# A change to a kernel

A Trainium2 kernel in raw Bass. Each change is traced through the code before it is run; then its result is given, and at the end why.

## The inputs

The reference program's inputs, by name, type and shape:

~~~text
x: float32 [32, 32, 512]
cond_128: float32 [32, 128]
fside_S_0: float32 [32]
L0_cond_weight: float32 [32, 8, 9]
L0_cond_c_weight: float32 [32, 128]
L0_ffn_w_gate: float32 [8, 170, 64]
L0_ffn_w_up: float32 [8, 170, 64]
L0_ffn_w_down: float32 [8, 64, 170]
L1_cond_W0: float32 [128, 128]
L1_cond_b0: float32 [128]
L1_cond_W1: float32 [128, 128]
L1_cond_b1: float32 [128]
L1_cond_W2: float32 [128, 8]
L1_cond_b2: float32 [8]
L1_cond_weight: float32 [8, 32, 32, 1]
L1_cond_bias_k: float32 [8, 32]
L1_ffn_gate_w: float32 [32, 512]
L1_ffn_expert_w: float32 [32, 512, 512]
L1_ffn_expert_b: float32 [32, 512]
~~~

## The kernel

This version passes the check below. Parts that the changes do not touch are left out, as marked.

~~~python
import concourse.bass as bass
from concourse import mybir
from contextlib import ExitStack
F32 = mybir.dt.float32
F32R = mybir.dt.float32r
BF16 = mybir.dt.bfloat16
I32 = mybir.dt.int32
U32 = mybir.dt.uint32
ALU = mybir.AluOpType
ACT = mybir.ActivationFunctionType
AX = mybir.AxisListType
P = 128
NB, CH, D = 32, 32, 512
TOK = NB * CH
NT = TOK // P
NPT = P // CH
R = D // P
TAPS = 9
QW = P + 2
OCT = 8
IN8, HID8, OUT8 = D // OCT, 170, D // OCT
OB = P // OCT
HC = -(-HID8 // OB)
HALF = TOK // 2
TPH = NT // 2
BW = HC * IN8
KC = 8
E = 32
DC = D // P
U = 8
NW = 2 * U
# ... lines 32 to 37 stand in the diff
PADROW = 1 << 20
NA, QUAD, PAIR = 16, P // 4, P // 2
# ... lines 40 to 66 left out
C_ONE = C_THR + CHUNKS
# ... lines 68 to 77 left out
def split(ap, group):
    out, at = [], 0
    for _, w in GROUPS[group]:
# ... lines 81 to 83 left out
def build_adaln_ffn(nc, a):
    ctx = ExitStack()
    with ctx:
# ... lines 87 to 95 left out
        def region(size):
            at = cur[0]
# ... lines 98 to 100 left out
        def put(name, shape, dt, at):
            return nc.alloc_sbuf_tensor_at(name, shape, dt, offset=at)
# ... lines 103 to 110 left out
            def put(self, name, shape, dt):
                n = 4 if dt != BF16 else 2
                for s in shape[1:]:
                    n *= s
                t = put(name, shape, dt, self.at)
                self.at += -(-n // 32) * 32
                assert self.at <= self.end, name
                return t
        MB = R * HC * P * 4
        YB = R * TOK * 4
        r_w = region(EARLY * DC * D * 4)
        r_m = region(2 * MB)
        mg = put("mg", [P, R, HC, P], F32R, r_m)
        mu = put("mu", [P, R, HC, P], F32R, r_m + MB)
        r_y = region(2 * YB)
        y0hi = put("y0hi", [P, R, TOK], F32R, r_y)
        y0lo = put("y0lo", [P, R, TOK], F32R, r_y + YB)
        r_h = region(2 * HC * HALF * 4)
        hhi = put("hhi", [P, HC, HALF], F32R, r_h)
        hlo = put("hlo", [P, HC, HALF], F32R, r_h + HC * HALF * 4)
        md = own("md", [P, HC, D], F32R)
        acc = own("acc", [P, NT, D], F32)
        r_t = region(4 * D * 4)
        stmp = put("stmp", [P, 2, D], F32, r_t)
        htmp = put("htmp", [P, 2, D], F32, r_t + 2 * D * 4)
        combT = put("combT", [P, 2, P], F32, r_t)
        r_yr = region(2 * D * 4)
# ... lines 138 to 154 stand in the diff
        perm, wrep, bkr = split(mix[:], "mix")
        perm = perm.bitcast(BF16).rearrange("p (k o) -> p k o", k=OCT)
# ... lines 157 to 162 stand in the diff
        yg = [ex.put(f"yg{i}", [P, D], F32) for i in range(FIRST)]
        xT = [ex.put(f"xT{i}", [P, DC, P], F32) for i in range(2)]
        res = [ex.put(f"res{i}", [P, D], F32) for i in range(U - 1)]
# ... lines 166 to 169 left out
        before = ex.put("before", [E, XMAX], F32)
# ... lines 171 to 177 left out
        parts = put("parts", [P, NT, 2, D], F32, r_w)
# ... lines 179 to 187 left out
        attx = own("attx", [P, NT, KC], F32)
        aggb = own("aggb", [P, NT], F32)
        small = own("small", [P, 46], F32)
        att, sm, wsc, thr, nthr, sud, gap_th, sidf, mx, keyc, cols = (
            small[:, at:at + w] for at, w in ((0, KC), (8, 4), (12, 3), (15, 3), (18, 3), (21, 1), (22, 2), (24, 2), (26, 8), (34, 1), (35, 8)))
        att, sm, keyc, cols = att[0:NB], sm[0:NB], keyc[0:E], cols[0:E]
# ... lines 194 to 204 left out
        at_rank_row = own("at_rank_row", [P, E], F32)
        at_rank, rank_row = at_rank_row[0:E], at_rank_row[:]
# ... lines 207 to 215 stand in the diff
        XT, RS = bank[0:2], bank[2:4]
        COMBT = (BT, BY)
        def logit_bank(j):
            return DN[0] if j == TPH - 1 else G[0]
        def position_bank(j):
            return DN[0] if j in (TPH - 2, TPH - 1) else (UU[0] if j < TPH else G[0])
        def sem(name):
            return ctx.enter_context(nc.semaphore(name))
# ... lines 224 to 241 stand in the diff
        y_mm, y_done, yt_mm, yt_done, lg_mm = (sem(s) for s in ("y_mm", "y_done", "yt_mm", "yt_done", "lg_mm"))
        y_stored = [sem(f"y_stored{i}") for i in range(2)]
        gap_done, th_done, choice_done, pos_mm, pos_done, slots_done, combt_done, eb_mm, acc2_done = (
            sem(s) for s in ("gap_done", "th_done", "choice_done", "pos_mm", "pos_done", "slots_done", "combt_done", "eb_mm", "acc2_done"))
        recs_out = sem("recs_out")
        combt_mm, amat_done = sem("combt_mm"), sem("amat_done")
        cnt_mm, more_done, incl_mm, before_done, list_mm, todo_done = (
            sem(s) for s in ("cnt_mm", "more_done", "incl_mm", "before_done", "list_mm", "todo_done"))
        recs_in = [sem(f"recs_in{g}") for g in range(len(RECS))]
        hist_mm, rank_done, order_mm, order_done, offset_done = (sem(s) for s in ("hist_mm", "rank_done", "order_mm", "order_done", "offset_done"))
        further_in = [sem(f"further_in{u}") for u in range(XU)]
        yg_in = [sem(f"yg_in{b}") for b in range(U)]
        res_out = [sem(f"res_out{b}") for b in range(U)]
        part_in = [sem(f"part_in{j}") for j in range(NT)]
        pool_steps = sem("pool_steps")
        xt_mm, xt_done, r_mm, res_done = (sem(s) for s in ("xt_mm", "xt_done", "r_mm", "res_done"))
# ... lines 258 to 264 stand in the diff
        ones = cf[:, C_ONE:C_ONE + P]
        def recs_group(t):
# ... lines 267 to 284 stand in the diff
            sp.dma_start(slots.rearrange("(c p e) w -> p c (e w)", p=P, e=E),
                         a["pads"].unsqueeze(1).to_broadcast([P, CHUNKS + 1, 4 * E])).then_inc(pads_in, 16)
            def load_w(r):
                b = buffer(r)
                e = sp.value_load(order[0:1, r:r + 1], min_val=0, max_val=E - 1)
                if r >= NA:
                    sp.wait_ge(w_in[b], 16)
                    sp.wait_ge(r_mm, released(b))
                sp.dma_start(wbuf[b][:], a["w"][bass.ds(e, 1)].rearrange("a p c d -> p (a c) d")).then_inc(w_in[b], 16)
            def load_recs(g):
                t0, t1 = RECS[g - 1] if g else 0, RECS[g]
                for p0, w, r, pos in TILES[t0]:
                    sp.dma_start(recs[p0:p0 + w, t0:t1], slots_v[pos:pos + w, r:r + t1 - t0]).then_inc(recs_in[g], 16)
            def store_y(j):
                sp.wait_ge(y_done, j + 1)
                sp.dma_start(y_tab[P * j:P * (j + 1)], yv[:, j % 2]).then_inc(y_stored[j % 2], 16)
# ... lines 301 to 306 stand in the diff
                        load_w(r)
                    sp.wait_ge(u_mm, 2 * HC)
                    sp.wait_ge(g_mm, 2 * HC)
                    sp.wait_ge(recs_out, 2 * TPH * 16)
# ... lines 311 to 328 left out
            with sp.If(bodies > 0):
                with sp.Fori(1, bodies + 1) as g:
                    for u in range(XU):
# ... lines 332 to 334 left out
                        sp.wait_ge(res_out[u], g * 16 + 16 * (len(range(u, TS, U)) - 1))
                        load_further(r, c, u)
                        sp.wait_ge(r_mm, g * XU + (TS + u - 2 * XU + 1))
                        sp.dma_start(wbuf[u][:], a["w"][bass.ds(e, 1)].rearrange("a p c d -> p (a c) d")).then_inc(w_in[u], 16)
            for b in range(U):
                static = len(range(b, TS, U))
                sp.wait_ge(res_out[b], bodies * 16 + 16 * static if b < XU else 16 * static)
            for j in range(NT):
# ... lines 343 to 348 stand in the diff
                pool.wait_ge(slots_done, j + 1)
                for k in range(2):
                    pool.indirect_dma_start(out=slots, out_offset=bass.IndirectOffsetOnAxis(ap=sid[:, j, k:k + 1], axis=0),
                                            in_=rec[:, j, k], in_offset=None).then_inc(recs_out, 16)
            last_early, last_token, last_row = pool.to_reg(HALF - 1), pool.to_reg(TOK - 1), pool.to_reg(2 * TOK - 1)
            def gather(n, b, slot, first=False):
# ... lines 355 to 398 left out
                        scatter(g * XU + (TS + u - XU), u, TS + u)
        @block.scalar
# ... lines 401 to 446 stand in the diff
                    act.wait_ge(h_done, n - 1)
                nc.scalar.activation(stmp[:, n % 2], G[n % 2][:], ACT.Silu, scale=wsc[:, 0:1]).then_inc(silu_done, 1)
            def hid_hi(n):
                act.wait_ge(h_done, n + 1)
                nc.scalar.activation(hhi[:, n % HC], htmp[:, n % 2], ACT.Copy).then_inc(hhi_done, 1)
            def y_evac(j):
                act.wait_ge(y_mm, j + 1)
                if j == 0:
                    act.wait_ge(y0lo_done, NT)
# ... lines 456 to 459 left out
            def yt_evac(j):
# ... lines 461 to 463 left out
                nc.scalar.activation(yT[:].rearrange("p c t -> p (c t)"), BT[:], ACT.Copy).then_inc(yt_done, 1)
            def combt_evac(half):
                act.wait_ge(combt_mm, half + 1)
                if half == 0:
                    act.wait_ge(hlo_done, 2 * HC)
                nc.scalar.activation(combT[:, half], COMBT[half][:, 0:P], ACT.Copy).then_inc(combt_done, 1)
# ... lines 470 to 484 stand in the diff
                        if c == 1:
                            yt_evac(TPH - 1)
# ... lines 487 to 526 left out
        def _(dve):
            chain = [0]
            def link(*results):
                for ins in results:
# ... lines 531 to 562 stand in the diff
                nc.vector.tensor_tensor(bd[:, t].rearrange("p (b o) -> p b o", b=NPT),
# ... lines 564 to 604 stand in the diff
                if n >= 2:
                    dve.wait_ge(hhi_done, n - 1)
                    dve.wait_ge(hlo_done, n - 1)
                nc.vector.tensor_tensor(htmp[:, n % 2], UU[n % 2][:], stmp[:, n % 2], ALU.mult).then_inc(h_done, 1)
            def hid_lo(n):
                dve.wait_ge(hhi_done, n + 1)
                nc.vector.tensor_tensor(hlo[:, n % HC], htmp[:, n % 2], hhi[:, n % HC].bitcast(F32), ALU.subtract).then_inc(hlo_done, 1)
# ... lines 612 to 671 left out
            for half in range(2):
                for c in range(HC):
                    n = half * HC + c
                    if half == 1:
# ... lines 676 to 687 left out
                        if c == 7:
                            place(1)
# ... lines 690 to 700 stand in the diff
                    if t >= 2:
                        choose(j - 2)
# ... lines 703 to 758 left out
            link(nc.vector.tensor_scalar(junk[0:1, 0:XMAX // XU], cf[0:1, C_IO:C_IO + XMAX:XU], lst[:, 4 * XMAX:4 * XMAX + 1], 0.0, ALU.is_lt, ALU.add,
                                         accum_out=lg[0:1, 0:1]))
# ... lines 761 to 772 left out
            for j in range(NT):
                dve.wait_ge(part_in[j], 16)
                link(nc.vector.tensor_tensor(acc[:, j], acc[:, j], parts[:, j, 0], ALU.add))
                nc.vector.tensor_tensor(acc[:, j], acc[:, j], parts[:, j, 1], ALU.add).then_inc(sum_done, 1)
# ... lines 777 to 869 stand in the diff
                    pe.wait_ge(y_done, j)
                mm(BY[:], bd[:, j], acc[:, j], start=True, stop=True).then_inc(y_mm, 1)
# ... lines 872 to 898 left out
            def bias(half):
# ... lines 900 to 918 left out
            def across(t, n, b, half_, bank_):
# ... lines 920 to 957 left out
            def down(j):
# ... lines 959 to 970 left out
                for c in range(HC):
# ... lines 972 to 974 left out
                    for part, h in enumerate((hhi, hlo)):
                        v = mm(DN[j % 2][:], h[:, c, P * t:P * (t + 1)], md[:, c], start=(c == 0 and part == 0), stop=(c == HC - 1 and part == 1))
                    if c == HC - 1:
                        v.then_inc(d_mm, 1)
# ... lines 979 to 999 stand in the diff
            positions(NT - 2)
# ... lines 1001 to 1061 left out
def layouts(i):
# ... lines 1063 to 1068 left out
    xp = np.zeros((4, R, per, NB, QW), f)
# ... lines 1070 to 1075 left out
    wc = np.zeros((R, per, 3, 4, R, per), f)
# ... lines 1077 to 1082 left out
    out["wc"] = np.tile(wc.reshape(CH, 3, P), (4, 1, 1))
# ... lines 1084 to 1089 left out
    base = np.zeros((P, 3, BW), f)
# ... lines 1091 to 1099 left out
    o["b01"] = np.stack([i["L1_cond_b0"], i["L1_cond_b1"]], 1)
    o["w0"], o["w1"], o["w2"] = i["L1_cond_W0"], i["L1_cond_W1"], i["L1_cond_W2"]
    o["wrep"] = np.tile(i["L1_cond_weight"][..., 0].transpose(2, 1, 0), (NPT, 1, 1))
    o["bkr"] = np.tile(i["L1_cond_bias_k"].T, (NPT, 1))
    o["gwt"] = i["L1_ffn_gate_w"].T.reshape(DC, P, E).transpose(1, 0, 2)
    out["w"] = i["L1_ffn_expert_w"].reshape(E, D, DC, P).transpose(0, 3, 2, 1)
# ... lines 1106 to 1114 stand in the diff
    for n in range(1, OCT):
        S[0, n, n] = S[n, 0, n] = 1
        S[n, n, 0] = -1
# ... lines 1118 to 1121 left out
    perm = np.zeros((OCT, OB, OCT, OCT, OB), f)
# ... lines 1123 to 1145 left out
    for group, parts in GROUPS.items():
# ... lines 1147 to 1163 left out
~~~

## The check

Each version is built for the chip and then run in the instruction-level simulator with its race detector on. The run must end, and the outputs must be finite and agree with the reference within bounds. A version can fail by a data race, a semaphore race, a deadlock, NaN or inf, wrong values, a read of memory that it has not written, or a refusal by the build. The simulator fills memory that was never written with NaN and refuses most reads of bytes that still belong to an earlier tile. The race detector takes semaphore waits and drains, with what follows from them, as order. Queue order serves between TensorE's matmuls and transposes, except in the row-tile case below; on another engine it does not order a compute instruction's write after an earlier compute instruction's read, whatever the distance. It also counts as data races, when nothing orders them, two engines on one PSUM bank and 32-partition quadrant, reads included; two matmuls from different row tiles of one tiling mode into one bank and quadrant; and two Pool instructions in which different Q7 cores both read or both write the same 16 partitions, the cores being counted from each operand's start partition. A wait on an engine's compute instruction covers its earlier compute instructions. Most reads of SBUF or PSUM bytes last written under another tensor's name are refused, padding included.

## Change 1, to the kernel above

~~~diff
--- before.py
+++ after.py
@@ -32,6 +32,9 @@
 EARLY, MIDDLE, SOON = 3, 9, 12
 LAG = 5
 XU = 2
+FILLS = 10
+CUT = 6
+FIRST_TILES = (2, 3, 0, 1, 4, 5, 6, 7)
 CHUNKS = TOK // P
 XMAX = 32
 assert 2 * TOK // P + E // 2 <= XMAX
@@ -138,17 +141,18 @@
         yv = put("yv", [P, 2, D], F32, r_yr)
         yT = own("yT", [P, DC, P], F32)
         su = Cursor(r_h, 2 * HC * HALF * 4)
-        xp = su.put("xp", [P, NB, QW], F32)
-        base = su.put("base", [P, 3, BW], F32)
-        wc = su.put("wc", [P, 3, P], F32)
+        xp_first = su.put("xp_first", [P, NB // 2, QW], F32)
         nets = su.put("nets", [P, NETS], F32)
-        cbt = su.put("cbt", [P, NB], F32)
-        sel = su.put("sel", [NB, NT, P], F32)
+        sel = su.put("sel", [NB, P + NT * KC], F32)
+        att_by_tile = su.put("att_by_tile", [NB, NT, KC], F32)
+        att_raw = su.put("att_raw", [NB, KC], F32)
         cond, cwt, w0s, w1s, w2s, b01, rows = split(nets[:], "nets")
         h1, h2 = (su.put(n, [P, NB], F32) for n in ("h1", "h2"))
         asum = su.put("asum", [P, 3], F32)
+        base = put("base", [P, 3, BW], F32, r_h + 2 * HC * HALF * 4 - 3 * BW * 4)
+        assert su.at <= r_h + 2 * HC * HALF * 4 - 3 * BW * 4
         low = put("low", [P, BW], F32, r_t)
-        mag = put("mag", [P, BW], F32, r_t + 2 * D * 4)
+        fill = put("fill", [P, 512], BF16, r_t + 2 * D * 4)
         sw = Cursor(r_w, EARLY * DC * D * 4)
         tern = sw.put("tern", [P, 3, BW], BF16)
         mix = sw.put("mix", [P, MIX], F32)
@@ -157,6 +161,12 @@
         wrep = wrep.rearrange("p (o k) -> p o k", k=KC)
         prod = sw.put("prod", [P, CH, KC], F32)
         aggt = sw.put("aggt", [P, CH], F32)
+        wc = sw.put("wc", [P, 3, P], F32)
+        xp_second = sw.put("xp_second", [P, NB // 2, QW], F32)
+        xps = (xp_first, xp_second)
+        mag = sw.put("mag", [P, BW], F32)
+        low_rest = sw.put("low_rest", [P, BW], F32)
+        cbt = sw.put("cbt", [P, NB], F32)
         convs = put("convs", [P, 2, NPT, P], F32, r_yr)
         ex = Cursor(r_w, EARLY * DC * D * 4 + 2 * MB + 2 * YB)
         wbuf = [ex.put(f"wbuf{b}", [P, DC, D], F32) for b in range(MIDDLE)]
@@ -207,9 +217,12 @@
         below = own("below", [E, E], F32)
         order = own("order", [1, E], I32)
         bank = [ctx.enter_context(nc.psum_tensor(f"bank{i}", [P, 512], F32)) for i in range(8)]
-        CONV = bank[0:2]
-        PG, PU = bank[2:4], bank[5:7]
+        CONV = bank
+        ACROSS = {2: bank[4], 3: bank[7], 0: bank[5], 1: bank[6], 4: bank[4], 5: bank[5], 6: bank[6], 7: bank[7]}
+        PG, PU = bank[5:7], bank[2:4]
         PD = (bank[4], bank[7])
+        NETS_BANK, SCALE_BANK = bank[4], bank[7]
+        SCALES = (SCALE_BANK[:, NB:NB + 1], SCALE_BANK[:, NB + 1:NB + 2], NETS_BANK[:, 0:1])
         G, UU, DN = bank[0:2], bank[2:4], bank[5:7]
         BY, BT = bank[4], bank[7]
         EBB = DN + [BT, BY]
@@ -224,18 +237,21 @@
         wc_in, cf_in, nets_in, mix_in, sel_in, kept_in, eb_in = (
             sem(s) for s in ("wc_in", "cf_in", "nets_in", "mix_in", "sel_in", "kept_in", "eb_in"))
         base_in = [sem(f"base_in{m}") for m in range(3)]
-        XPG = (0, 1, 2, 4, 8)
-        xp_in = [sem(f"xp_in{g}") for g in range(len(XPG) - 1)]
+        xp_in = [sem(f"xp_in{half}") for half in range(2)]
+        perm_in = sem("perm_in")
+        fill_set, cbt_done = sem("fill_set"), sem("cbt_done")
         acc_in = sem("acc_in")
         pads_in = sem("pads_in")
         w_in = [sem(f"w_in{b}") for b in range(NW)]
         dve_chain = sem("dve_chain")
         ctx_mm = sem("ctx_mm")
         h1_mm, h1_done, h2_mm, h2_done = (sem(s) for s in ("h1_mm", "h1_done", "h2_mm", "h2_done"))
-        att_mm, att_max, att_exp, att_done = (sem(s) for s in ("att_mm", "att_max", "att_exp", "att_done"))
+        att_mm, att_out, att_max, att_exp, att_done = (sem(s) for s in ("att_mm", "att_out", "att_max", "att_exp", "att_done"))
         attx_mm, attx_done, mix_done = (sem(s) for s in ("attx_mm", "attx_done", "mix_done"))
-        asum_done, scale_mm, thr_done, tern_done = (sem(s) for s in ("asum_done", "scale_mm", "thr_done", "tern_done"))
-        pg_mm, pg_done, pu_mm, pu_done, pd_mm, pd_done = (sem(s) for s in ("pg_mm", "pg_done", "pu_mm", "pu_done", "pd_mm", "pd_done"))
+        asum_done, scale_mm, thr_done, tern_done, low_done, tern_rest = (
+            sem(s) for s in ("asum_done", "scale_mm", "thr_done", "tern_done", "low_done", "tern_rest"))
+        pg_mm, pg_done, pu_mm, pd_mm = (sem(s) for s in ("pg_mm", "pg_done", "pu_mm", "pd_mm"))
+        pu_even, pu_odd, pu_rest, pd_low, pd_high = (sem(s) for s in ("pu_even", "pu_odd", "pu_rest", "pd_low", "pd_high"))
         conv_mm, convs_done, across_mm, y0hi_done, y0lo_done = (sem(s) for s in ("conv_mm", "convs_done", "across_mm", "y0hi_done", "y0lo_done"))
         g_mm, u_mm, silu_done, h_done, hhi_done, hlo_done = (sem(s) for s in ("g_mm", "u_mm", "silu_done", "h_done", "hhi_done", "hlo_done"))
         d_mm, acc_done = sem("d_mm"), sem("acc_done")
@@ -258,7 +274,12 @@
         sum_done, out_done = sem("sum_done"), sem("out_done")
         def by_token(y0, g):
             return y0[:, :, P * g:P * (g + 1)].rearrange("p r (m o) -> p r m o", o=CH // 4)
-        from_across = BT[:].rearrange("p (m r o) -> p r m o", r=R, o=CH // 4)
+        def from_across(t):
+            return ACROSS[t][:].rearrange("p (m r o) -> p r m o", r=R, o=CH // 4)
+        def chunks(c0, c1):
+            return lambda of: of.rearrange("p (r c o) -> p r c o", r=R, o=OB)[:, :, c0:c1]
+        def in_bank(b, c0, c1):
+            return b[:, 0:R * (c1 - c0) * OB].rearrange("p (r c o) -> p r c o", r=R, o=OB)
         ident = cf[:, C_ID:C_ID + P]
         iota = cf[:, C_IO:C_IO + E]
         bmask = cf[:, C_MK:C_MK + NPT]
@@ -267,18 +288,27 @@
             g = next(i for i, end in enumerate(RECS) if t < end)
             return recs_in[g], 16 * len(TILES[t])
         block = ctx.enter_context(nc.Block())
-        BESIDE_TABLES = {0: ("across", 1), 2: ("across", 2), 3: ("conv", 2), 4: ("across", 3), 6: ("across", 4), 7: ("conv", 3),
-                         8: ("across", 5), 10: ("across", 6), 12: ("across", 7)}
+        MIXED = {4: (0,), 5: (1,), 6: (2, 3), 7: (4,), 9: (5,), 10: (6, 7)}
+        def beside(c):
+            first, second = [], []
+            if c < 4:
+                first += [("gate", 2 * c), ("up", 2 * c)]
+                second += [("gate", 2 * c + 1), ("up", 2 * c + 1)]
+            if 2 <= c < 6:
+                first += [("down", 2 * c - 4)]
+                second += [("down", 2 * c - 3)]
+            return first, second
         @block.sync
         def _(sp):
+            sp.dma_start(base[:, 0], a["base"][:, 0]).then_inc(base_in[0], 16)
+            sp.dma_start(mix[:, 0:OCT * P // 2], a["mix"][:, 0:OCT * P // 2]).then_inc(perm_in, 16)
             sp.dma_start(wc[:], a["wc"]).then_inc(wc_in, 16)
-            for n, (g0, g1) in enumerate(zip(XPG, XPG[1:])):
-                sp.dma_start(xp[:, NPT * g0:NPT * g1], a["xp"][:, NPT * g0:NPT * g1]).then_inc(xp_in[n], 16)
-                if n == 0:
-                    for m in range(3):
-                        sp.dma_start(base[:, m], a["base"][:, m]).then_inc(base_in[m], 16)
-                    sp.dma_start(mix[:], a["mix"]).then_inc(mix_in, 16)
+            sp.dma_start(xp_first[:], a["xp"][:, 0:NB // 2]).then_inc(xp_in[0], 16)
+            for m in range(1, 3):
+                sp.dma_start(base[:, m], a["base"][:, m]).then_inc(base_in[m], 16)
             sp.dma_start(sel[:], a["sel"]).then_inc(sel_in, 16)
+            sp.dma_start(mix[:, OCT * P // 2:], a["mix"][:, OCT * P // 2:]).then_inc(mix_in, 16)
+            sp.dma_start(xp_second[:], a["xp"][:, NB // 2:]).then_inc(xp_in[1], 16)
             sp.dma_start(kept[:], a["kept"]).then_inc(kept_in, 16)
             sp.dma_start(eb[:], a["eb"]).then_inc(eb_in, 16)
             sp.dma_start(acc[:], a["x"].rearrange("(j p) d -> p j d", p=P)).then_inc(acc_in, 16)
@@ -301,6 +331,7 @@
             for j in range(NT):
                 if j == TPH:
                     sp.wait_ge(pd_mm, OCT)
+                    sp.wait_ge(conv_mm, 2)
                     sp.wait_ge(mix_done, NT)
                     sp.wait_ge(order_done, 1)
                     for r in range(EARLY):
@@ -343,6 +374,18 @@
                 sp.dma_start(parts[:, j], r_tab_v[:, j]).then_inc(part_in[j], 16)
         @block.gpsimd
         def _(pool):
+            def quantize_rest(i, m, c0, c1):
+                pool.wait_ge(thr_done, m + 1)
+                if i:
+                    pool.wait_ge(tern_rest, i)
+                of = chunks(c0, c1) if m < 2 else (lambda whole: whole)
+                nc.gpsimd.tensor_scalar(of(low_rest[:]), of(base[:, m]), nthr[:, m:m + 1], None, ALU.is_lt).then_inc(low_done, 1)
+                nc.gpsimd.tensor_scalar(of(tern[:, m]), of(base[:, m]), thr[:, m:m + 1], None, ALU.is_gt).then_inc(low_done, 1)
+                pool.wait_ge(low_done, 2 * i + 2)
+                nc.gpsimd.tensor_tensor(of(tern[:, m]), of(tern[:, m]), of(low_rest[:]), ALU.subtract).then_inc(tern_rest, 1)
+            quantize_rest(0, 0, CUT, HC)
+            quantize_rest(1, 1, CUT, HC)
+            quantize_rest(2, 2, 0, HC)
             pool.wait_ge(pads_in, 16)
             pool.wait_ge(kept_in, 16)
             def keep_record(j):
@@ -401,46 +444,39 @@
         def _(act):
             act.dma_start(nets[:], a["nets"]).then_inc(nets_in, 16)
             act.dma_start(cf[:], a["cf"]).then_inc(cf_in, 16)
-            for m in range(3):
-                act.wait_ge(base_in[m], 16)
-                if m:
-                    act.wait_ge(asum_done, m)
-                nc.scalar.activation(mag[:], base[:, m], ACT.Abs, accum_out=asum[:, m:m + 1]).then_inc(asum_done, 1)
-            def conv_hi(g):
-                act.wait_ge(across_mm, g + 1)
-                nc.scalar.activation(by_token(y0hi, g), from_across, ACT.Copy).then_inc(y0hi_done, 1)
+            def conv_hi(i):
+                act.wait_ge(across_mm, i + 1)
+                nc.scalar.activation(by_token(y0hi, FIRST_TILES[i]), from_across(FIRST_TILES[i]), ACT.Copy).then_inc(y0hi_done, 1)
             for hm, bcol, h, hd in ((h1_mm, 0, h1, h1_done), (h2_mm, 1, h2, h2_done)):
                 act.wait_ge(hm, 1)
-                nc.scalar.activation(h[:], BY[:, NB * bcol:NB * (bcol + 1)], ACT.Gelu, bias=b01[:, bcol:bcol + 1]).then_inc(hd, 1)
-                if bcol == 0:
-                    conv_hi(0)
+                nc.scalar.activation(h[:], NETS_BANK[:, NB * bcol:NB * (bcol + 1)], ACT.Gelu, bias=b01[:, bcol:bcol + 1]).then_inc(hd, 1)
+            act.wait_ge(att_mm, 1)
+            nc.scalar.activation(att_raw[:], NETS_BANK[0:NB, 64:64 + KC], ACT.Copy).then_inc(att_out, 1)
+            def gate_table(k):
+                act.wait_ge(pg_mm, k + 1)
+                nc.scalar.activation(mg[:, :, 0:CUT, OB * k:OB * (k + 1)], in_bank(PG[k % 2], 0, CUT), ACT.Copy).then_inc(pg_done, 1)
+            def gate_rest(k):
+                act.wait_ge(pg_mm, OCT + k + 1)
+                nc.scalar.activation(mg[:, :, CUT:HC, OB * k:OB * (k + 1)], in_bank(PG[0], CUT, HC), ACT.Copy).then_inc(pg_done, 1)
             def up_table(k):
                 act.wait_ge(pu_mm, k + 1)
-                nc.scalar.activation(mu[:, 2:4, :, OB * k:OB * (k + 1)],
-                                     PU[1][:, 0:BW // 2].rearrange("p (r c o) -> p r c o", r=2, o=OB), ACT.Copy).then_inc(pu_done, 1)
-            def gate_table(k):
-                act.wait_ge(pg_mm, k + 1)
-                for h_ in range(2):
-                    v = nc.scalar.activation(mg[:, 2 * h_:2 * h_ + 2, :, OB * k:OB * (k + 1)],
-                                             PG[h_][:, 0:BW // 2].rearrange("p (r c o) -> p r c o", r=2, o=OB), ACT.Copy)
-                v.then_inc(pg_done, 1)
-            def down_table(k):
+                nc.scalar.activation(mu[:, :, 0:CUT, OB * k:OB * (k + 1)], in_bank(PU[0], 0, CUT), ACT.Copy).then_inc(pu_even, 1)
+            def down_low(k):
                 act.wait_ge(pd_mm, k + 1)
-                for h_, (c0, c1) in enumerate(((0, 6), (6, HC))):
-                    v = nc.scalar.activation(md[:, c0:c1, OUT8 * k:OUT8 * (k + 1)],
-                                             PD[h_][:, 0:(c1 - c0) * OUT8].rearrange("p (c o) -> p c o", o=OUT8), ACT.Copy)
-                v.then_inc(pd_done, 1)
-            for g in range(NT):
-                gate_table(g)
-                if g + 1 < NT:
-                    conv_hi(g + 1)
-                up_table(g)
-                if g == 1:
-                    act.wait_ge(att_max, 1)
-                    nc.scalar.activation(att, BY[0:NB, 64:64 + KC], ACT.Exp, bias=sm[:, 1:2], accum_out=sm[:, 2:3]).then_inc(att_exp, 1)
-                if g == 4:
-                    act.wait_ge(attx_mm, 1)
-                    nc.scalar.activation(attx[:].rearrange("p g k -> p (g k)"), BY[:, P:P + NT * KC], ACT.Copy).then_inc(attx_done, 1)
+                nc.scalar.activation(md[:, 0:CUT, OUT8 * k:OUT8 * (k + 1)],
+                                     PD[0][:, 0:CUT * OUT8].rearrange("p (c o) -> p c o", o=OUT8), ACT.Copy).then_inc(pd_low, 1)
+            for k in range(OCT):
+                gate_table(k)
+            conv_hi(0)
+            up_table(0)
+            conv_hi(1)
+            up_table(2)
+            conv_hi(2)
+            conv_hi(3)
+            up_table(4)
+            up_table(6)
+            act.wait_ge(att_max, 1)
+            nc.scalar.activation(att, att_raw[:], ACT.Exp, bias=sm[:, 1:2], accum_out=sm[:, 2:3]).then_inc(att_exp, 1)
             def silu(n):
                 act.wait_ge(g_mm, n + 1)
                 if n >= 2:
@@ -470,15 +506,26 @@
             def weight_tanh(j):
                 act.wait_ge(gap_done, j + 1)
                 nc.scalar.activation(th, gap, ACT.Tanh, scale=0.5).then_inc(th_done, 1)
-            act.wait_ge(tern_done, 3)
+            act.wait_ge(tern_done, 2)
             for half in range(2):
                 for c in range(HC):
                     n = half * HC + c
-                    if half == 0 and 1 <= c <= OCT:
-                        down_table(c - 1)
-                    silu(n)
                     if c >= 1:
                         hid_hi(n - 1)
+                    silu(n)
+                    if half == 0:
+                        if c == 0:
+                            act.wait_ge(attx_mm, 1)
+                            nc.scalar.activation(attx[:].rearrange("p g k -> p (g k)"), SCALE_BANK[:, 0:NT * KC], ACT.Copy).then_inc(attx_done, 1)
+                        for part in beside(c):
+                            for kind, k in part:
+                                if kind == "gate":
+                                    gate_rest(k)
+                                if kind == "down":
+                                    down_low(k)
+                        if c in (7, 8):
+                            conv_hi(2 * c - 10)
+                            conv_hi(2 * c - 9)
                     if half == 1:
                         if c == 0:
                             y_evac(TPH - 1)
@@ -531,32 +578,45 @@
                     chain[0] += 1
                     ins.then_inc(dve_chain, 1)
                 dve.wait_ge(dve_chain, chain[0])
-            dve.wait_ge(cf_in, 16)
-            dve.wait_ge(ctx_mm, 1)
-            link(nc.vector.tensor_copy(cbt[:], PU[1][:, 0:NB]))
-            def scales(m0, m1):
-                dve.wait_ge(scale_mm, min(m0 + 1, 2))
-                link(nc.vector.tensor_scalar(wsc[:, m0:m1], PU[0][:, m0:m1], 1.0 / (OCT * HID8 * IN8), None, ALU.mult))
+            nc.vector.memset(fill[:], 1.0).then_inc(fill_set, 1)
+            def magnitudes(m):
+                dve.wait_ge(base_in[m], 16)
+                if m:
+                    dve.wait_ge(asum_done, m)
+                nc.vector.scalar_tensor_tensor(mag[:], base[:, m], -1.0, base[:, m], ALU.mult, ALU.max, accum_out=asum[:, m:m + 1]).then_inc(asum_done, 1)
+            def scales(m):
+                dve.wait_ge(scale_mm, m + 1)
+                link(nc.vector.tensor_scalar(wsc[:, m:m + 1], SCALES[m], 1.0 / (OCT * HID8 * IN8), None, ALU.mult))
+                link(nc.vector.tensor_scalar(thr[:, m:m + 1], wsc[:, m:m + 1], 0.5, None, ALU.mult),
+                     nc.vector.tensor_scalar(nthr[:, m:m + 1], wsc[:, m:m + 1], -0.5, None, ALU.mult))
                 nc.vector.engine_nop().then_inc(thr_done, 1)
-                link(nc.vector.tensor_scalar(thr[:, m0:m1], wsc[:, m0:m1], 0.5, None, ALU.mult),
-                     nc.vector.tensor_scalar(nthr[:, m0:m1], wsc[:, m0:m1], -0.5, None, ALU.mult))
-            def quantize(m):
-                link(nc.vector.tensor_scalar(low[:], base[:, m], nthr[:, m:m + 1], None, ALU.is_lt))
-                nc.vector.scalar_tensor_tensor(tern[:, m], base[:, m], thr[:, m:m + 1], low[:], ALU.is_gt, ALU.subtract).then_inc(tern_done, 1)
-                dve.wait_ge(tern_done, m + 1)
-            def conv_evac(g):
-                dve.wait_ge(conv_mm, g // 2 + 1)
-                if g >= 2:
-                    dve.wait_ge(across_mm, g - 1)
-                nc.vector.tensor_tensor(convs[:, g % 2], CONV[g % 2][:].rearrange("p (n q) -> p n q", n=NPT),
+            def quantize_first(m):
+                of = chunks(0, CUT)
+                if m:
+                    dve.wait_ge(tern_done, m)
+                link(nc.vector.tensor_scalar(of(low[:]), of(base[:, m]), nthr[:, m:m + 1], None, ALU.is_lt))
+                nc.vector.scalar_tensor_tensor(of(tern[:, m]), of(base[:, m]), thr[:, m:m + 1], of(low[:]), ALU.is_gt, ALU.subtract).then_inc(tern_done, 1)
+            def conv_evac(i):
+                g = FIRST_TILES[i]
+                dve.wait_ge(conv_mm, g // TPH + 1)
+                if i >= 2:
+                    dve.wait_ge(across_mm, i - 1)
+                nc.vector.tensor_tensor(convs[:, i % 2], CONV[g][:].rearrange("p (n q) -> p n q", n=NPT),
                                         cbt[:, NPT * g:NPT * (g + 1)].unsqueeze(2).to_broadcast([P, NPT, P]), ALU.add).then_inc(convs_done, 1)
-            def conv_lo(g):
-                dve.wait_ge(y0hi_done, g + 1)
-                nc.vector.tensor_tensor(by_token(y0lo, g), from_across, by_token(y0hi, g).bitcast(F32), ALU.subtract).then_inc(y0lo_done, 1)
+            def conv_lo(i):
+                g = FIRST_TILES[i]
+                dve.wait_ge(y0hi_done, i + 1)
+                nc.vector.tensor_tensor(by_token(y0lo, g), from_across(g), by_token(y0hi, g).bitcast(F32), ALU.subtract).then_inc(y0lo_done, 1)
             def up_table(k):
                 dve.wait_ge(pu_mm, k + 1)
-                nc.vector.tensor_copy(mu[:, 0:2, :, OB * k:OB * (k + 1)],
-                                      PU[0][:, 0:BW // 2].rearrange("p (r c o) -> p r c o", r=2, o=OB)).then_inc(pu_done, 1)
+                nc.vector.tensor_copy(mu[:, :, 0:CUT, OB * k:OB * (k + 1)], in_bank(PU[1], 0, CUT)).then_inc(pu_odd, 1)
+            def up_rest(k):
+                dve.wait_ge(pu_mm, OCT + k + 1)
+                nc.vector.tensor_copy(mu[:, :, CUT:HC, OB * k:OB * (k + 1)], in_bank(PG[1], CUT, HC)).then_inc(pu_rest, 1)
+            def down_high(k):
+                dve.wait_ge(pd_mm, k + 1)
+                nc.vector.tensor_copy(md[:, CUT:HC, OUT8 * k:OUT8 * (k + 1)],
+                                      PD[1][:, 0:(HC - CUT) * OUT8].rearrange("p (c o) -> p c o", o=OUT8)).then_inc(pd_high, 1)
             def mixed_kernel(t):
                 link(nc.vector.tensor_tensor(prod[:], wrep, attx[:, t].unsqueeze(1).to_broadcast([P, CH, KC]), ALU.mult))
                 link(nc.vector.tensor_reduce(aggt[:], prod[:], AX.X, ALU.add))
@@ -564,41 +624,36 @@
                                         aggt[:].unsqueeze(1).to_broadcast([P, NPT, CH]),
                                         bmask.unsqueeze(2).to_broadcast([P, NPT, CH]), ALU.mult).then_inc(mix_done, 1)
                 dve.wait_ge(mix_done, t + 1)
-            scales(0, 1)
-            quantize(0)
+            magnitudes(0)
+            scales(0)
+            quantize_first(0)
+            dve.wait_ge(ctx_mm, 1)
+            nc.vector.tensor_copy(cbt[:], SCALE_BANK[:, 0:NB]).then_inc(cbt_done, 1)
+            dve.wait_ge(cbt_done, 1)
+            magnitudes(1)
+            scales(1)
             conv_evac(0)
-            conv_evac(1)
-            scales(1, 3)
+            quantize_first(1)
+            for i in range(1, TPH):
+                conv_evac(i)
+            for k in range(1, OCT, 2):
+                up_table(k)
+            for i in range(TPH):
+                conv_lo(i)
+            dve.wait_ge(att_out, 1)
+            link(nc.vector.reduce_max(sm[:, 0:1], att_raw[:], axis=AX.X))
+            nc.vector.tensor_scalar(sm[:, 1:2], sm[:, 0:1], -1.0, None, ALU.mult).then_inc(att_max, 1)
+            magnitudes(2)
+            dve.wait_ge(att_exp, 1)
+            dve.wait_ge(sel_in, 16)
+            link(nc.vector.reciprocal(sm[:, 3:4], sm[:, 2:3]))
+            link(nc.vector.tensor_scalar(att, att, sm[:, 3:4], None, ALU.mult))
+            nc.vector.tensor_tensor(att_by_tile[:], att.unsqueeze(1).to_broadcast([NB, NT, KC]),
+                                    sel[:, P:].rearrange("n (t k) -> n t k", k=KC), ALU.mult).then_inc(att_done, 1)
+            scales(2)
             nc.vector.tensor_tensor(sud, wsc[:, 1:2], wsc[:, 2:3], ALU.mult).then_inc(dve_chain, 1)
             chain[0] += 1
-            quantize(1)
-            conv_evac(2)
-            conv_lo(0)
-            for g in range(NT):
-                if g in (2, 4):
-                    conv_evac(g + 2)
-                up_table(g)
-                if g == 0:
-                    conv_evac(3)
-                if g + 1 < NT:
-                    conv_lo(g + 1)
-                if g == 0:
-                    quantize(2)
-                if g in (2, 4):
-                    conv_evac(g + 3)
-                if g == 1:
-                    dve.wait_ge(att_mm, 1)
-                    link(nc.vector.reduce_max(sm[:, 0:1], BY[0:NB, 64:64 + KC], axis=AX.X))
-                    nc.vector.tensor_scalar(sm[:, 1:2], sm[:, 0:1], -1.0, None, ALU.mult).then_inc(att_max, 1)
-                if g == 2:
-                    dve.wait_ge(att_exp, 1)
-                    link(nc.vector.reciprocal(sm[:, 3:4], sm[:, 2:3]))
-                    nc.vector.tensor_scalar(att, att, sm[:, 3:4], None, ALU.mult).then_inc(att_done, 1)
-                if g == NT - 1:
-                    dve.wait_ge(attx_done, 1)
-                    dve.wait_ge(mix_in, 16)
-                    link(nc.vector.tensor_tensor(prod[:, 0:NT, :], attx[:], bkr.unsqueeze(1).to_broadcast([P, NT, KC]), ALU.mult))
-                    link(nc.vector.tensor_reduce(aggb[:], prod[:, 0:NT, :], AX.X, ALU.add))
+            dve.wait_ge(cf_in, 16)
             def hidden(n):
                 dve.wait_ge(silu_done, n + 1)
                 dve.wait_ge(u_mm, n + 1)
@@ -690,11 +745,40 @@
                             place(2)
                         if c == 8:
                             place(3)
-                    hidden(n)
-                    if c >= 1:
-                        hid_lo(n - 1)
-                    if half == 0 and 1 <= c <= NT:
-                        mixed_kernel(c - 1)
+                    if half == 0:
+                        first, second = beside(c)
+                        if c == 1:
+                            dve.wait_ge(attx_done, 1)
+                            dve.wait_ge(mix_in, 16)
+                            link(nc.vector.tensor_tensor(prod[:, 0:NT, :], attx[:], bkr.unsqueeze(1).to_broadcast([P, NT, KC]), ALU.mult))
+                            link(nc.vector.tensor_reduce(aggb[:], prod[:, 0:NT, :], AX.X, ALU.add))
+                        if c in (7, 8):
+                            conv_evac(2 * c - 10)
+                            conv_evac(2 * c - 9)
+                        if c == 7:
+                            dve.wait_ge(tern_rest, 3)
+                        if c >= 1:
+                            hid_lo(n - 1)
+                        for kind, k in first:
+                            if kind == "up":
+                                up_rest(k)
+                            if kind == "down":
+                                down_high(k)
+                        hidden(n)
+                        for kind, k in second:
+                            if kind == "up":
+                                up_rest(k)
+                            if kind == "down":
+                                down_high(k)
+                        if c in (8, 9):
+                            conv_lo(2 * c - 12)
+                            conv_lo(2 * c - 11)
+                        for t in MIXED.get(c, ()):
+                            mixed_kernel(t)
+                    else:
+                        hidden(n)
+                        if c >= 1:
+                            hid_lo(n - 1)
                 hid_lo(half * HC + HC - 1)
                 for t in range(TPH):
                     j = half * TPH + t
@@ -777,93 +861,145 @@
         @block.tensor
         def _(pe):
             mm = nc.tensor.matmul
-            def conv(i, shifts):
-                if 0 in shifts:
-                    if 2 * i in XPG:
-                        pe.wait_ge(xp_in[XPG.index(2 * i)], 16)
-                    if i == 0:
-                        pe.wait_ge(xp_in[XPG.index(1)], 16)
-                    if i >= 1:
-                        pe.wait_ge(convs_done, 2 * i)
+            def conv(half, shifts):
                 for s in shifts:
                     for g in range(4):
-                        for t in (2 * i, 2 * i + 1):
+                        for t in range(TPH):
                             at = CH * ((g + t) % 4)
-                            v = mm(CONV[t % 2][CH * g:CH * (g + 1)].rearrange("p (n q) -> p n q", n=NPT), wc[at:at + CH, s, CH * g:CH * (g + 1)],
-                                   xp[at:at + CH, NPT * t:NPT * (t + 1), s:s + P], start=(s == 0), stop=(s == 2))
+                            v = mm(CONV[TPH * half + t][CH * g:CH * (g + 1)].rearrange("p (n q) -> p n q", n=NPT),
+                                   wc[at:at + CH, s, CH * g:CH * (g + 1)], xps[half][at:at + CH, NPT * t:NPT * (t + 1), s:s + P],
+                                   start=(s == 0), stop=(s == 2))
                 if 2 in shifts:
                     v.then_inc(conv_mm, 1)
-            def across_conv(g):
-                pe.wait_ge(convs_done, g + 1)
-                if g >= 1:
-                    pe.wait_ge(y0lo_done, g)
+            def across_conv(i):
+                pe.wait_ge(convs_done, i + 1)
                 for b in range(NPT):
-                    v = nc.tensor.transpose(BT[:, P * b:P * (b + 1)], convs[:, g % 2, b], ident)
+                    v = nc.tensor.transpose(ACROSS[FIRST_TILES[i]][:, P * b:P * (b + 1)], convs[:, i % 2, b], ident)
                 v.then_inc(across_mm, 1)
-            def table(k, m, banks, made, used):
-                if k >= 1:
-                    pe.wait_ge(used, 2 * k if m == 1 else k)
-                cut = BW // 2 if m < 2 else 6 * OUT8
-                for h_, (c0, c1) in enumerate(((0, cut), (cut, BW))):
-                    v = mm(banks[h_][:, 0:c1 - c0], perm[:, k], tern[:, m, c0:c1], start=True, stop=True)
-                v.then_inc(made, 1)
-            pe.wait_ge(wc_in, 16)
-            def scale(m0, m1):
-                pe.wait_ge(asum_done, m1)
-                mm(PU[0][:, m0:m1], ones, asum[:, m0:m1], start=True, stop=True).then_inc(scale_mm, 1)
-            conv(0, (0,))
+            def scale(m):
+                pe.wait_ge(asum_done, m + 1)
+                if m == 1:
+                    pe.wait_ge(cbt_done, 1)
+                mm(SCALES[m], ones, asum[:, m:m + 1], start=True, stop=True).then_inc(scale_mm, 1)
+            def gate_table(k):
+                if k == 0:
+                    pe.wait_ge(tern_done, 1)
+                    pe.wait_ge(perm_in, 16)
+                if k >= 2:
+                    pe.wait_ge(pg_done, k - 1)
+                mm(in_bank(PG[k % 2], 0, CUT), perm[:, k], chunks(0, CUT)(tern[:, 0]), start=True, stop=True).then_inc(pg_mm, 1)
+            def up_table(k):
+                if k == 0:
+                    pe.wait_ge(tern_done, 2)
+                if k >= 2:
+                    pe.wait_ge((pu_even, pu_odd)[k % 2], k // 2)
+                mm(in_bank(PU[k % 2], 0, CUT), perm[:, k], chunks(0, CUT)(tern[:, 1]), start=True, stop=True).then_inc(pu_mm, 1)
+            def gate_rest(k):
+                if k == 0:
+                    pe.wait_ge(tern_rest, 1)
+                else:
+                    pe.wait_ge(pg_done, OCT + k)
+                mm(in_bank(PG[0], CUT, HC), perm[:, k], chunks(CUT, HC)(tern[:, 0]), start=True, stop=True).then_inc(pg_mm, 1)
+            def up_rest(k):
+                if k == 0:
+                    pe.wait_ge(tern_rest, 2)
+                else:
+                    pe.wait_ge(pu_rest, k)
+                mm(in_bank(PG[1], CUT, HC), perm[:, k], chunks(CUT, HC)(tern[:, 1]), start=True, stop=True).then_inc(pu_mm, 1)
+            def down_table(k):
+                if k == 0:
+                    pe.wait_ge(attx_done, 1)
+                    pe.wait_ge(tern_rest, 3)
+                else:
+                    pe.wait_ge(pd_low, k)
+                    pe.wait_ge(pd_high, k)
+                for bank_, c0, c1 in ((PD[0], 0, CUT), (PD[1], CUT, HC)):
+                    v = mm(bank_[:, 0:(c1 - c0) * OUT8], perm[:, k], tern[:, 2, c0 * OUT8:c1 * OUT8], start=True, stop=True)
+                v.then_inc(pd_mm, 1)
+            pe.wait_ge(fill_set, 1)
+            for _ in range(FILLS):
+                mm(bank[0][:], fill[:, 0:P], fill[:], start=True, stop=True)
             pe.wait_ge(nets_in, 16)
             pe.wait_ge(cf_in, 16)
-            mm(PU[1][:, 0:NB], cwt, cond, start=True, stop=False)
-            mm(PU[1][:, 0:NB], rows[0:1, 0:P], ones[0:1, 0:NB], start=False, stop=True).then_inc(ctx_mm, 1)
-            mm(BY[:, 0:NB], w0s, cond, start=True, stop=True).then_inc(h1_mm, 1)
+            mm(SCALE_BANK[:, 0:NB], cwt, cond, start=True, stop=False)
+            mm(SCALE_BANK[:, 0:NB], rows[0:1, 0:P], ones[0:1, 0:NB], start=False, stop=True).then_inc(ctx_mm, 1)
+            mm(NETS_BANK[:, 0:NB], w0s, cond, start=True, stop=True).then_inc(h1_mm, 1)
+            scale(0)
+            pe.wait_ge(h1_done, 1)
+            mm(NETS_BANK[:, NB:2 * NB], w1s, h1[:], start=True, stop=True).then_inc(h2_mm, 1)
+            pe.wait_ge(h2_done, 1)
+            mm(NETS_BANK[0:NB, 64:64 + KC], h2[:], w2s, start=True, stop=False)
+            mm(NETS_BANK[0:NB, 64:64 + KC], ones[0:1, 0:NB], rows[0:1, P:P + KC], start=False, stop=True).then_inc(att_mm, 1)
+            gate_table(0)
+            gate_table(1)
+            pe.wait_ge(wc_in, 16)
+            pe.wait_ge(xp_in[0], 16)
+            conv(0, (0,))
+            gate_table(2)
             conv(0, (1,))
-            scale(0, 1)
+            gate_table(3)
             conv(0, (2,))
-            pe.wait_ge(thr_done, 1)
-            scale(1, 3)
-            pe.wait_ge(h1_done, 1)
-            mm(BY[:, NB:2 * NB], w1s, h1[:], start=True, stop=True).then_inc(h2_mm, 1)
+            scale(1)
+            for k in range(4, OCT):
+                gate_table(k)
+            pe.wait_ge(att_out, 1)
             across_conv(0)
-            conv(1, range(3))
-            pe.wait_ge(mix_in, 16)
-            for g in range(OCT):
-                for m, banks, made, used in ((0, PG, pg_mm, pg_done), (1, PU, pu_mm, pu_done)):
-                    if g == 0:
-                        pe.wait_ge(tern_done, m + 1)
-                    table(g, m, banks, made, used)
-                    kind, t = BESIDE_TABLES.get(2 * g + m, (None, 0))
-                    if kind == "across":
-                        across_conv(t)
-                    elif kind == "conv":
-                        conv(t, range(3))
-                if g == 0:
-                    pe.wait_ge(h2_done, 1)
-                    mm(BY[0:NB, 64:64 + KC], h2[:], w2s, start=True, stop=False)
-                    mm(BY[0:NB, 64:64 + KC], ones[0:1, 0:NB], rows[0:1, P:P + KC], start=False, stop=True).then_inc(att_mm, 1)
-                if g == 3:
-                    pe.wait_ge(sel_in, 16)
-                    pe.wait_ge(att_done, 1)
-                    for t in range(NT):
-                        v = mm(BY[:, P + KC * t:P + KC * (t + 1)], sel[:, t], att, start=True, stop=True)
-                    v.then_inc(attx_mm, 1)
+            pe.wait_ge(thr_done, 2)
+            across_conv(1)
             pe.wait_ge(pg_done, OCT)
-            pe.wait_ge(pu_done, 2 * OCT)
+            across_conv(2)
+            up_table(0)
+            up_table(1)
+            across_conv(3)
+            up_table(2)
+            up_table(3)
+            def products(bank_, tab, n, half, parts):
+                for r in range(R):
+                    for part in parts:
+                        v = mm(bank_[:], tab[:, r, n % HC], (y0hi, y0lo)[part][:, r, HALF * half:HALF * (half + 1)],
+                               start=(r == 0 and part == 0), stop=(r == R - 1 and part == 1))
+                return v
+            def tables_beside(part):
+                for kind, k in part:
+                    if kind == "gate":
+                        gate_rest(k)
+                    if kind == "up":
+                        up_rest(k)
+                    if kind == "down":
+                        down_table(k)
+            def first_chunks():
+                pe.wait_ge(convs_done, TPH)
+                pe.wait_ge(y0hi_done, TPH)
+                products(G[0], mg, 0, 0, (0,))
+                up_table(4)
+                up_table(5)
+                products(G[1], mg, 1, 0, (0,))
+                up_table(6)
+                up_table(7)
+                pe.wait_ge(pu_even, OCT // 2)
+                pe.wait_ge(pu_odd, OCT // 2)
+                products(UU[0], mu, 0, 0, (0,))
+                products(UU[1], mu, 1, 0, (0,))
+                pe.wait_ge(y0lo_done, TPH)
+                for n in range(2):
+                    first, second = beside(n)
+                    products(G[n], mg, n, 0, (1,)).then_inc(g_mm, 1)
+                    if n == 0:
+                        scale(2)
+                        pe.wait_ge(att_done, 1)
+                        mm(SCALE_BANK[:, 0:NT * KC], sel[:, 0:P], att_by_tile[:].rearrange("n t k -> n (t k)"), start=True, stop=True).then_inc(attx_mm, 1)
+                    tables_beside(first)
+                    products(UU[n], mu, n, 0, (1,)).then_inc(u_mm, 1)
+                    tables_beside(second)
             def hidden(n, half):
-                c = n % HC
-                if n < 2:
-                    pe.wait_ge(convs_done, NT - 1 + n)
-                if n % HC == 0:
-                    pe.wait_ge(y0hi_done, (half + 1) * TPH)
-                    pe.wait_ge(y0lo_done, (half + 1) * TPH)
-                for banks, tab, used, made in ((G, mg, silu_done, g_mm), (UU, mu, h_done, u_mm)):
-                    if n >= 2:
-                        pe.wait_ge(used, n - 1)
-                    for r in range(R):
-                        for part, y in enumerate((y0hi, y0lo)):
-                            v = mm(banks[n % 2][:], tab[:, r, c], y[:, r, HALF * half:HALF * (half + 1)],
-                                   start=(r == 0 and part == 0), stop=(r == R - 1 and part == 1))
-                    v.then_inc(made, 1)
+                first, second = beside(n) if half == 0 else ((), ())
+                if n == CUT:
+                    pe.wait_ge(pg_done, 2 * OCT)
+                    pe.wait_ge(pu_rest, OCT)
+                for banks, tab, used, made, part in ((G, mg, silu_done, g_mm, first), (UU, mu, h_done, u_mm, second)):
+                    pe.wait_ge(used, n - 1)
+                    products(banks[n % 2], tab, n, half, (0, 1)).then_inc(made, 1)
+                    tables_beside(part)
             def y(j):
                 pe.wait_ge(acc_done, j + 1)
                 if j >= 1:
@@ -979,21 +1115,24 @@
                     if c in steps:
                         step, tile = steps[c]
                         step(tile)
+            first_chunks()
             for half in range(2):
-                for c in range(HC):
+                for c in range(0 if half else 2, HC):
                     if half == 1 and c == 1:
                         pe.wait_ge(amat_done, TPH - 1)
                     hidden(half * HC + c, half)
-                    if half == 0 and c < OCT:
-                        if c == 0:
-                            pe.wait_ge(attx_done, 1)
-                            pe.wait_ge(y0lo_done, NT)
-                            pe.wait_ge(tern_done, 3)
-                        table(c, 2, PD, pd_mm, pd_done)
+                    if half == 0 and c == 6:
+                        pe.wait_ge(pd_low, OCT)
+                        pe.wait_ge(pd_high, OCT)
+                        pe.wait_ge(xp_in[1], 16)
+                        conv(1, range(3))
+                    if half == 0 and c in (7, 8):
+                        across_conv(2 * c - 10)
+                        across_conv(2 * c - 9)
                     if half == 1 and c in beside_hidden:
                         for step, tile in beside_hidden[c]:
                             step(tile)
-                pe.wait_ge(pd_done, OCT)
+                pe.wait_ge(y0lo_done, NT)
                 for t in range(TPH):
                     down(half * TPH + t)
             product(0, 0, 1)
@@ -1106,9 +1245,10 @@
     out["eb"] = np.tile(i["L1_ffn_expert_b"], (TPH, 1))
     def bf16_bits(v):
         return (np.ascontiguousarray(v).view(np.uint32) >> 16).astype(np.uint16).reshape(P, -1).view(f)
-    sel = np.zeros((NB, NT, P), f)
+    sel = np.zeros((NB, P + NT * KC), f)
     for b in range(NB):
-        sel[b, b // NPT, b % NPT * CH:(b % NPT + 1) * CH] = 1
+        sel[b, b % NPT * CH:(b % NPT + 1) * CH] = 1
+        sel[b, P + b // NPT * KC:P + (b // NPT + 1) * KC] = 1
     out["sel"] = sel
     S = np.zeros((OCT, OCT, OCT), f)
     S[0, 0, 0] = 1
~~~

### Trace

1. Hunks in order.
- Constants FILLS=10, CUT=6, FIRST_TILES.
- SBUF: `xp` splits into `xp_first` (r_h) and `xp_second` (r_w); `base` pinned at the end of r_h; `fill` at r_t; `wc`, `mag`, `cbt` move to r_w; new `low_rest` (r_w), `att_by_tile`, `att_raw`; `sel` reshaped.
- PSUM: CONV uses all 8 banks; ACROSS on banks 4 to 7; PG=bank 5,6; PU=bank 2,3; NETS_BANK=4, SCALE_BANK=7.
- New semaphores, helpers `chunks`, `in_bank`, `beside`, MIXED.
- SP: load order, `perm_in`, a wait on `conv_mm` 2.
- Pool: three `quantize_rest` calls.
- ACT, DVE, PE: schedules rewritten; `magnitudes` moves to DVE.
- Host: new `sel`.

2. Numbers. HC=11, OB=16, BW=704, TPH=4. `in_bank(b,0,6)` covers 4·6·16=384 columns, the rest 4·5·16=320; both fit 512. r_h is 45056 bytes, `hlo` starts at 22528, `base` is 8448 bytes at 36608, which is `hlo` chunks 6.9 to 10. `base[:,0]` 36608–39424, `base[:,2]` 42240–45056. `xp_first` is 16·130·4=8320 bytes. NETS and MIX are left out, so the cursor totals cannot be formed.

3. Early banks on PE. Bank 7: ctx matmuls write columns 0:32, `scale(0)` column 32. DVE `scales(0)` waits `scale_mm` 1, and the `cbt` copy follows. `scale(1)` waits `cbt_done` 1. `across_conv(1)` into bank 7 follows `pe.wait_ge(thr_done, 2)`. Bank 4: `across_conv(0)` follows `att_out` 1. `conv(0)` interleaves with `gate_table` on banks 5,6 only. PU banks 2,3 held tiles 2,3; `across_conv(2)` waited `convs_done` 3 before `up_table(0)`, covering evacuations i=0,1. Closed.

4. Banks 5,6 after the gate tables. `pg_done` 8 precedes `across_conv(2)`. Later `gate_rest(0)` and `up_rest(0)` follow `pe.wait_ge(y0lo_done, TPH)`, so `conv_lo(2)`, `conv_lo(3)` have read them. `scale(2)` on bank 4 and the `attx` matmul on bank 7 follow the same wait. `scales(2)` reads bank 4 before `down_table(0)`, through `tern_rest` 3, which needs `thr_done` 3.

5. Is `thr_done` a completion signal? `engine_nop().then_inc(thr_done, 1)` comes after `link`, which waits `dve_chain` for both writes. Pool's reads of `thr`, `nthr` are ordered that way.

6. Pool `quantize_rest(0,0,6,11)`:
`nc.gpsimd.tensor_scalar(of(low_rest[:]), of(base[:, m]), nthr..)` and next `nc.gpsimd.tensor_scalar(of(tern[:, m]), of(base[:, m]), thr..)` with no wait between. Both read `base` from partition 0 over 128 partitions, so core k reads partitions 16k.. in both. No different cores meet. The subtraction waits `low_done` 2i+2; the next call waits `tern_rest` i before rewriting `low_rest`. DVE writes `tern` chunks 0:6, Pool 6:11: disjoint bytes. Operands are SBUF only. The in-place `tensor_tensor` mixes BF16 and F32 inputs; the Trainium skill does not say whether GpSimd refuses that.

7. `fill` against `htmp`. `fill` lies at r_t+4096, `htmp[:,0]`. PE reads it first; `hidden(0)` on DVE waits `u_mm` 1, which covers earlier matmuls. `low` at r_t against `stmp`: `silu(0)` follows `act.wait_ge(tern_done, 2)`, which is the last DVE read of `low`. Closed.

8. `hhi` chunk c spans 2048c.., over the `su` tensors. `hid_hi(0)` writes 0–2048, inside `xp_first`, after `h_done` 1, after `conv(0)`. Chunks 4 on cover `nets`, `sel`, `att_by_tile`, `h1`, `h2`, `asum`. All their readers precede `u_mm` 1 on PE, or are ordered through it: `att_raw` via `att_exp`→`att_done`→`attx` matmul→`u_mm` 1. DVE's `reduce_max` on `att_raw` is linked. `hid_lo(6)` at c=7 follows `dve.wait_ge(tern_rest, 3)`, which closes `base` against Pool. DVE's own reads of `base` are covered by the wait on `scale_mm` 3 and by `u_mm`, which follow `asum_done` 3 and `tern_done` 2.

9. `att_by_tile` reads `sel` after `sel_in`; PE reads `sel[:,0:P]` after `att_done`. Arithmetic: out[p,(t,k)] = Σ_b [b%4=p//32][b//4=t] att[b,k], equal to the old per-tile matmul. `wsc[:,0]` reaches ACT by `tern_done`. `sud` is incremented on the chain and covered by the next `link`.

10. Deadlock test, first chunks. PE `up_table(2)` needs `pu_even` 1: ACT runs `conv_hi(0)`, `up_table(0)`; available. `up_table(3)` needs `pu_odd` 1: DVE has done `conv_evac(1..3)`, needing `across_mm` 1,2; available. `up_table(4)` needs `pu_even` 2, `first_chunks` needs `y0hi_done` 4: both in ACT's order. `att_max` comes after `conv_lo`, `up_table(7)`; PE supplies `pu_mm` 8 before needing `y0lo_done`. No cycle.

11. Chunks 0 to 5. PE n=0: G, scale, attx, gate_rest0, up_rest0, UU0, gate_rest1, up_rest1. DVE c=0: up_rest0, hidden0, up_rest1. ACT c=0: silu0, attx, gate0, gate1. ACT c=1 now runs `hid_hi(0)` before `silu(1)`; `h_done` 1 is reachable. At c=2 PE: G2, gate4, up4, down0, UU2, gate5, up5, down1; DVE: hid_lo1, up4, down_high0, hidden2, up5, down_high1; ACT: hid_hi1, silu2, gate4, down_low0, gate5, down_low1. PE's UU2 waits `h_done` 1; consistent. Counts end at `pg_done` 16, `pu_rest` 8, `pd_low` and `pd_high` 8 by c=5.

12. `conv(1)` after `hidden(6)` writes banks 4 to 7. Banks 4,7 follow `pd_low`/`pd_high` 8, banks 5,6 follow the n==CUT waits. Row tiles: for bank t, g=0..3 use row tile (g+t)%4 into quadrant g, constant over s; different row tiles hit different quadrants. Does a full-array matmul next to them count? It is another tiling mode, outside the rule. `across_conv(4)` writes bank 4 after `convs_done` 5, its own evacuation. For c=7: PE G7, UU7 (needs `h_done` 6), then across 4,5; DVE c=7 evacuates 4,5 (needs `across_mm` 3,4), then hidden7. c=8: DVE evac 6,7 needs `across_mm` 5,6; ACT `conv_hi(4,5)` at c=7 after silu7; DVE `conv_lo(4,5)` at c=8, `conv_lo(6,7)` at c=9. ACT and DVE on one ACROSS bank are ordered by `y0hi_done`. Evac 6 reads bank 6 while ACT reads bank 4 or 5: different banks.

13. `convs[:, i%2]` reuse waits `across_mm` i−1. `down` and `y` follow `y0lo_done` NT, freeing banks 4 to 7. `mixed_kernel(t)` order 0..7 matches `mix_done` t+1; `bd`'s location is left out, and its writes at c=4..10 run later than before. SP's weight loads into r_w wait `pd_mm` 8, `conv_mm` 2, `mix_done` 8; `cbt` reads are covered since `mix_done` 8 follows evac 7 on DVE, `low_rest` via `pd_mm`, `mag` via `asum_done`. `md` reads follow `pd_low`/`pd_high` 8.

14. `mag` rewrite waits `asum_done` m. `magnitudes` uses `accum_out` with op1=max; whether the accumulator then adds or takes max is not printed, and the Trainium skill does not say.

15. Weighing. No certain fault appears in the printed lines. Open are the accumulate operation in `magnitudes`, the mixed BF16 and F32 `tensor_tensor` on GpSimd (step 6), space in the two cursors, and omitted lines. The riskiest new access is `hid_lo(6)` over `base`, closed by `dve.wait_ge(tern_rest, 3)`. The version is expected to pass.

Verdict before the run: it passes the check (chance of passing: 66 in 100).

### Result

The version passed the check. It also gave the right result on a Trainium2 chip.

## Why change 1 passed

A near version failed with a data race:

~~~text
PsumBankConflict: PSUM bank conflict (core 0): PE WRITE(bank5) and the earlier DVE READ(bank5) both use PSUM bank 5, partitions 0-31, and nothing orders them: the earlier instruction is DVE instruction #95 and engine PE is only synchronized with DVE instructions through #93.
Prior Instruction I-1776 : DVE TensorTensor wait:S[y0hi_done]>=6 out=[dt.float32r@y0lo_52_set+640:[[4096, 128], [1024, 4], [1, 128]]] in=[dt.float32@bank5_set:[[512, 128], [8, 4], [32, 16], [1, 8]], dt.float32@y0hi_51_set+640:[[4096, 128], [1024, 4], [1, 128]]] op=AluOpType.subtract  update:S[y0lo_done]++1
[cut]
~~~

From that version to this one:

~~~diff
--- before.py
+++ after.py
@@ -994,7 +994,4 @@
             def hidden(n, half):
                 first, second = beside(n) if half == 0 else ((), ())
-                if n == HC:
-                    pe.wait_ge(y0hi_done, NT)
-                    pe.wait_ge(y0lo_done, NT)
                 if n == CUT:
                     pe.wait_ge(pg_done, 2 * OCT)
@@ -1136,4 +1133,5 @@
                         for step, tile in beside_hidden[c]:
                             step(tile)
+                pe.wait_ge(y0lo_done, NT)
                 for t in range(TPH):
                     down(half * TPH + t)
~~~

The weakest place is the hand-over of PSUM bank 5. `ACROSS` puts tile 5 in `bank[5]`, and `DN = bank[5:7]` makes the same bank the target of `down(0)`. DVE's `conv_lo(5)` reads it at c=8, after `hidden(8)` and `conv_lo(4)`. PE's `hidden(10)` waits for `silu_done` 9 and `h_done` 9; the latest DVE instruction these cover is `hidden(8)`.

The near version held `pe.wait_ge(y0lo_done, NT)` under `if n == HC`, that is n=11, after `down(0)` to `down(3)`. Its message names the DVE read that waits `y0hi_done>=6` and writes `y0lo` at +640 = 128·5: `conv_lo(5)`, DVE #95. PE was synchronized only through #93, two instructions earlier, which fits `hidden(8)`. The PE write is cut from the message, but only the first half's `down` loop stands between the new and the old place of the wait, so the write lies in that loop, where `down(0)` targets `DN[0]`.

This version waits `y0lo_done` 8 just before the `down` loop. That covers all eight `conv_lo` reads and, through `dve.wait_ge(y0hi_done, i + 1)`, ACT's reads too, so the dropped `y0hi_done` wait is implied and the second half's `y0hi` and `y0lo` reads stay ordered.

The rule comes from the message and from the Trainium skill, "PSUM — Partial Sum Buffer": two engines on one bank and quadrant need a semaphore between them, since the chip raises a collision error when their accesses overlap in time. No chip run of the near version is shown (not run).

The trace in hindsight. Step 13 decided it: "`down` and `y` follow `y0lo_done` NT, freeing banks 4 to 7". Step 15 ranked `hid_lo(6)` over `base` as riskiest; the near run points to bank 5, while removal of the `tern_rest` 3 wait was not run. Steps 2, 8 and 13 rested on left-out lines: the sizes NETS and MIX, the offsets in the `su` cursor that follow from NETS, and the place of `bd`. The build, the check and the chip result settle the open doubts: both cursors fit, the mixed BF16 and F32 `tensor_tensor` on GpSimd (step 6) is accepted, and `accum_out` in `magnitudes` (step 14) gives scales that yield right values.

To carry over. When a change moves PSUM evacuations later and onto banks that carry a second name (`ACROSS` and `DN` on `bank[5]`), find the first TensorE write under the second name and check that a wait that covers the last reader stands before that write, not merely before the next reader of the evacuated data.
